# A change to a kernel

A Trainium2 kernel in raw Bass. Each change is traced through the code before it is run; then its result is given, and at the end why.

## The inputs

The reference program's inputs, by name, type and shape:

~~~text
L0_attn_x: float32 [1, 2048, 512]
L0_attn_ln1_g: float32 [512]
L0_attn_ln1_b: float32 [512]
L0_attn_ln2_g: float32 [512]
L0_attn_ln2_b: float32 [512]
L0_attn_tm_g: float32 [512]
L0_attn_tm_b: float32 [512]
L0_attn_time_decay: float32 [512]
L0_attn_time_first: float32 [512]
L0_attn_Wk: float32 [512, 512]
L0_attn_Wv: float32 [512, 512]
L0_attn_Wr: float32 [512, 512]
L0_attn_Wo: float32 [512, 512]
L0_attn_bo: float32 [512]
L0_attn_cm_g: float32 [512]
L0_attn_cm_b: float32 [512]
L0_attn_Wck: float32 [512, 2048]
L0_attn_Wcv: float32 [2048, 512]
L0_attn_Wcr: float32 [512, 512]
L0_ffn_gate_w: float32 [512, 32]
L0_ffn_e_bias: float32 [32]
L0_ffn_Wu: float32 [32, 512, 256]
L0_ffn_Wd: float32 [32, 256, 512]
L0_ffn_Wsu: float32 [512, 1024]
L0_ffn_Wsd: float32 [1024, 512]
~~~

## The kernel

This version passes the check below. Parts that the changes do not touch are left out, as marked.

~~~python
import concourse.bass as bass
from concourse import mybir
from contextlib import ExitStack
F = mybir.dt.float32
R = mybir.dt.float32r
HALF = mybir.dt.float16
I32 = mybir.dt.int32
U32 = mybir.dt.uint32
ALU = mybir.AluOpType
ACT = mybir.ActivationFunctionType
AX = mybir.AxisListType.X
P = 128
T, H = 2048, 512
NT = T // P
BT = 4
NB = NT // BT
BLK = BT * P
# ... lines 18 to 20 left out
SI = 1024
NSI = SI // P
# ... lines 23 to 25 left out
SLOT_TILES = T * TOPK // P + E
GROUP = 12
GROUP_MUL, GROUP_SHIFT = (1 << 17) // GROUP + 1, 17
PACK = 6
OWNER_BITS = 5
assert E == 1 << OWNER_BITS and SLOT_TILES % GROUP == 0 and GROUP % 4 == 0
assert all(n * GROUP_MUL >> GROUP_SHIFT == n // GROUP and n * GROUP_MUL < 1 << 24 for n in range(SLOT_TILES))
KB = 1024
SBUF0 = 16512
class Steps:
    def __init__(self, engine, sem, base=0):
        self.engine, self.sem, self.base, self.k = engine, sem, base, 0
    def do(self, instruction):
        self.k += 1
        instruction.then_inc(self.sem, 1)
        return self.k
    def sync(self, apart=False):
        (wait_apart if apart else type(self.engine).wait_ge)(self.engine, self.sem, self.base + self.k)
def wait_apart(engine, sem, value):
    engine.wait_ge(sem, value)
    engine.nop(nofuse=True)
def program(nc, a, out, scratch):
    ctx = ExitStack()
    sem_names = {}
    def sem(name):
        if name not in sem_names:
            sem_names[name] = ctx.enter_context(nc.semaphore(name))
        return sem_names[name]
    def at(name, shape, dt, kb):
        return nc.alloc_sbuf_tensor_at(name, shape, dt, offset=SBUF0 + int(kb * KB))
    with ctx:
        z_d = scratch("z_d", [T, H])
# ... lines 58 to 64 stand in the diff
        open_rows = shx_d[T - BLK:T].rearrange("(n p) (u d) -> p n u d", p=P, u=2)
        ident = at("ident", [P, P], F, 200.5)
        onesq = at("onesq", [P, P], F, 201)
        sbc = at("sbc", [P, H], F, 201.5)
        tf = at("tf", [P, C], F, 203.5)
        ages = at("ages", [P, NT], F, 203.5625)
        mean0 = at("mean0", [P, NT], F, 203.625)
        rstd0 = at("rstd0", [P, NT], F, 203.6875)
        zrow = at("zrow", [P, H], HALF, 203.75)
        nsc = at("nsc", [P, 16, BT], F, 204.75)
        nsci = at("nsci", [P, 2, BT], I32, 205)
        bns = at("bns", [P, BT, 6], F, 205.0625)
        bna = at("bna", [P, BT, 2], F, 205.1875)
        tri = at("tri", [P, P], HALF, 205.25)
        ones16 = at("ones16", [P, P], HALF, 205.5)
        wck = [[at(f"wck_{s}{q}", [P, C, BLK], R, 32 * n + 8 * q) for q in range(4)] for n, s in enumerate(("hi", "lo"))]
        wcr = [at(f"wcr_{s}", [P, C, H], R, 64 + 8 * n) for n, s in enumerate(("hi", "lo"))]
        g1b = at("g1b", [P, 2, H], F, 196.5)
        tdb = at("tdb", [P, H], F, 182)
        bob = at("bob", [P, H], F, 205.75)
        wo = at("wo", [P, C, H], F, 8)
        dec = at("dec", [P, 8, H], F, 16)
        pv = at("pv", [P, C, H], F, 16)
        tmp0 = at("tmp0", [P, BT, H], F, 24)
        xq = at("xq", [P, 8, H], F, 48)
        wv = at("wv", [P, C, H], F, 120)
        ages_row = at("ages_row", [P, T], F, 128)
        unused = at("unused", [P, T], F, 172.5)
        xs = at("xs", [P, C, BLK + 1], F, 186)
        mix = [[at(f"mix_{s}{n}", [P, C, BLK], R, kb) for s, kb in zip(("hi", "lo"), kbs)]
               for n, kbs in enumerate(((136, 144), (128, 172.5)))]
        wr = [at(f"wr_{s}", [P, C, H], R, kb) for s, kb in (("hi", 152.5), ("lo", 164.5))]
        wcv = [[at(f"wcv_{s}{n}", [P, C, H], R, kb) for s, kb in zip(("hi", "lo"), kbs)]
               for n, kbs in enumerate(((80, 88), (128, 172.5)))]
        mx = [at(f"mx{n}", [P, C, BLK], F, kb) for n, kb in enumerate((144, 172.5))]
        raws = {name: at(f"raw_{name}", [P, C, H], F, kb) for name, kb in (
# ... lines 101 to 103 left out
        zo = [at(f"zo{n}", [P, H], F, kb) for n, kb in enumerate((162.5, 194.5))]
        chain_f = at("chain_f", [P, 3, 12], F, 184)
        chain_i = at("chain_i", [P, 2, 12], I32, 184.25)
        tm_g, tm_b, decay, tf_g, om_g, tf_b, dsum, dwb, vm = (at(name, [P, C], F, 184.5 + n / 32) for n, name in enumerate(
# ... lines 108 to 110 left out
        bns0, bns1 = (at(name, [P, 4, 6], F, 185 + n / 4) for n, name in enumerate(("bns0", "bns1")))
        bna0, bna1 = (at(name, [P, 4, 2], F, 185.125 + n / 4) for n, name in enumerate(("bna0", "bna1")))
# ... lines 113 to 117 left out
        xcT = [at(f"xcT_{s}", [P, C, BLK + 1], R, 136 + 8.0625 * n) for n, s in enumerate(("hi", "lo"))]
        rc = at("rc", [P, BT, H], F, 152.5)
        ra = at("ra", [P, 2, BLK], F, 160.5)
        ksp = [at(f"ksp_{s}", [P, 2, BLK], R, 164.5 + 4 * n) for n, s in enumerate(("hi", "lo"))]
        hT = [at(f"hT_{c}", [P, 2, BLK], R, kb) for c, kb in enumerate((172.5, 176.5, 196, 186))]
# ... lines 123 to 128 left out
        wsu = [at(f"wsu_{s}", [P, C, SI], R, 16 * n) for n, s in enumerate(("hi", "lo"))]
        hT3 = at("hT3", [P, 2, C, BLK], R, 96)
        wsd = [at(f"wsd_{s}", [P, NSI, H], R, 32 + 16 * n) for n, s in enumerate(("hi", "lo"))]
# ... lines 132 to 134 left out
        big = [at(f"big{n}", [P, NT, E], F, kb) for n, kb in enumerate((186, 188, 190, 192, 196, 198))]
# ... lines 136 to 141 left out
        token = at("token", [P, NT], F, 181.375)
        four = at("four", [P, NT], F, 181.4375)
        before = at("before", [P, GROUPS, GROUPS], F, 181.5)
        top8 = at("top8", [P, NT, 8], F, 181.5625)
        ebias = at("ebias", [P, E], F, 200)
        small = at("small", [P, 8, NT * GROUPS], F, 182.1875)
        smi = at("smi", [P, 2, NT * GROUPS], I32, 184.1875)
        slot_i = at("slot_i", [P, TOPK, NT], I32, 184.6875)
        share = at("share", [P, NT, E], F, 158.5)
        ends_i = at("ends_i", [P, E], I32, 185.1875)
        owner_i = at("owner_i", [P, SLOT_TILES], I32, 185.3125)
        passes_i = at("passes_i", [P, 2], I32, 185.6875)
        rows_i = at("rows_i", [P, SLOT_TILES + GROUP], I32, 94.875)
        spare = at("spare", [P, SLOT_TILES], F, 207)
        hot_f = at("hot_f", [P, NT, SLOT_TILES], HALF, 194)
        WSLOTS = 8
        w8 = at("w8", [P, WSLOTS, C * EI + EI // P * H], F, 96)
        wu8, wd8 = w8[:, :, 0:C * EI], w8[:, :, C * EI:]
        XRING, YRING = 12, 6
        xg = [at(f"xg{n}", [P, H + E], F, 201 if n == XRING - 1 else 2.125 * (n % 6) + (185.75 if n < 6 else 80))
              for n in range(XRING)]
        xT4 = at("xT4", [P, 2, C * P], F, 180.5)
        a4 = at("a4", [P, 2, EI], F, 203.125)
        wus = [at(f"wus{n}", [P, C * EI], F, kb) for n, kb in enumerate((90.625, 160.5))]
        aT4 = at("aT4", [P, 2, 2, EI], R, 164.5)
        yo = [at(f"yo{n}", [P, H], F, kb) for n, kb in enumerate((172.5, 174.5, 176.5, 178.5, 198.5, 205.125))]
        wd_hi = [at(f"wd_hi{n}", [P, EI // P * H], R, kb) for n, kb in enumerate((72, 64, 168.5))]
        wd_lo = [at(f"wd_lo{n}", [P, EI // P * H], R, kb) for n, kb in enumerate((68, 76))]
# ... lines 170 to 177 stand in the diff
        def rsqrt_of(dve, st, v, y, half, magic, t):
            st.do(nc.vector.tensor_scalar(half, v.bitcast(I32), 1, None, ALU.logical_shift_right))
            st.sync()
            st.do(nc.vector.tensor_scalar(magic, half, -1.0, float(0x5F3759DF), ALU.mult, ALU.add))
            guess = magic.bitcast(F)
            for _ in range(3):
                st.sync()
                st.do(nc.vector.scalar_tensor_tensor(out=t, in0=guess, scalar=-0.5, in1=guess, op0=ALU.mult, op1=ALU.mult))
                st.sync()
                st.do(nc.vector.tensor_tensor(t, t, v, ALU.mult))
                st.sync()
                st.do(nc.vector.scalar_tensor_tensor(out=y, in0=t, scalar=1.5, in1=guess, op0=ALU.add, op1=ALU.mult))
                guess = y
            st.sync()
        def rsqrt(dve, st, v, y):
            rsqrt_of(dve, st, v, y, nsci[:, 0], nsci[:, 1], nsc[:, 15])
        STATS_STEPS = 2 * BT + 1
        def stats(dve, st, src, eps):
            for j in range(BT):
                st.do(nc.vector.bn_stats(bns[:, j], src[:, j]))
            st.sync(apart=True)
            for j in range(BT):
                st.do(nc.vector.bn_aggr(bna[:, j], bns[:, j]))
            st.sync()
            st.do(nc.vector.tensor_scalar(nsc[:, 1], bna[:, :, 1], eps, None, ALU.add))
            st.sync()
        SETS = ((0, 1), (2, 3, 4, 5), (6, 7, 8, 9), (10, 11, 12, 13), (14, 15))
        f1_flat = f1[:].rearrange("p a j d -> p (a j) d")
# ... lines 206 to 222 left out
        def dve_lo(dve, name):
            hi, lo = SPLITS[name]
            dve.wait_ge(sem("whi"), split_count(name))
            nc.vector.tensor_tensor(flat(lo), flat(raws[name]), flat(hi), ALU.subtract).then_inc(sem("wlo"), 1)
        def dve_params(dve, st):
# ... lines 228 to 231 left out
            st.do(nc.vector.tensor_tensor(om_g[:], tm_g[:], tf_g[:], ALU.subtract))
            st.do(nc.vector.tensor_copy(xs[:, :, 0:1], tf_b[:].unsqueeze(2)))
# ... lines 234 to 238 left out
        def dve_set(dve, st, g, middle=None):
# ... lines 240 to 243 left out
            for k, tile in enumerate(prev):
                st.do(nc.vector.bn_stats(bns1[:, k], xt(tile)))
            for k, tile in enumerate(cur):
                if tile == 1:
                    dve.wait_ge(sem("x1_in"), 16)
                elif tile % 2 == 0:
                    dve.wait_ge(sem(f"part_in{tile // 2}"), 16)
# ... lines 251 to 272 left out
            if cur:
# ... lines 274 to 276 left out
                for k, tile in enumerate(cur):
                    st.do(nc.vector.scalar_tensor_tensor(out=xt(tile), in0=xt(tile), scalar=bna0[:, k, 0:1],
                                                         in1=g1b[:, 0], op0=ALU.subtract, op1=ALU.mult))
# ... lines 280 to 282 left out
                for k, tile in enumerate(cur):
# ... lines 284 to 297 left out
        def pool_mix_lo(pool, b):
            hi, lo = mix[b % 2]
            for c in range(C):
                pool.wait_ge(sem("mixhi_in"), b * C + c + 1)
                nc.gpsimd.tensor_tensor(lo[:, c], mx[b % 2][:, c], hi[:, c], ALU.subtract).then_inc(sem("mixlo_in"), 1)
# ... lines 303 to 367 left out
        def stage1_scalar(act):
            for n, v in enumerate(("ln1_g", "ln1_b")):
# ... lines 370 to 428 left out
        def stage1_gpsimd(pool):
            nc.gpsimd.iota(ages[:], [[-P, NT]], base=T - 1, channel_multiplier=-1,
                           allow_small_or_imprecise_dtypes=True).then_inc(sem("ages_in"), 1)
            nc.gpsimd.iota(ages_row[:], [[1, T]], base=0, channel_multiplier=0,
# ... lines 433 to 435 left out
            nc.gpsimd.memset(zrow[:], 0.0).then_inc(sem("cst"), 1)
# ... lines 437 to 475 left out
        def pe_beta(pe):
            pe.wait_ge(sem("wv_in"), 16)
            pe.wait_ge(sem("pt_in"), 16 * 4)
            for h in range(C):
                for c in range(C):
                    i = nc.tensor.matmul(bank[7][:, h * P:(h + 1) * P], wv[:, c, h * P:(h + 1) * P],
                                         tm_b[:, c:c + 1].to_broadcast([P, P]),
# ... lines 483 to 526 left out
        def split_product(dst, lhs, rhs, n):
            parts = [(0, 0), (0, 1), (1, 0)]
            for c in range(n):
                for k, (l, r) in enumerate(parts):
# ... lines 531 to 541 left out
        def sp_raw(sp, name, rows):
            sp.dma_start(raws[name][:], rows).then_inc(sem(raw_loaded(name)[0]), 16)
        def sp_x(sp, n):
            sp.dma_start((f1_flat if n < 4 else xq[:])[:, 2 * (n % 4):2 * (n % 4) + 2], x_pairs[n]).then_inc(sem(f"part_in{n}"), 16)
# ... lines 546 to 558 left out
        def stage1_sync(sp):
# ... lines 560 to 563 left out
            for name, credit in (("u_in", 4), ("h_st", 16), ("kc_free", 2), ("klo_in", 2), ("vc_done", 2),
# ... lines 565 to 582 left out
            for n, v in enumerate(("ln2_g", "ln2_b", "cm_g", "cm_b")):
# ... lines 584 to 605 left out
        def xx(b, j):
            return f1[:, bass.ds(b & 1, 1), j].rearrange("p a d -> p (a d)")
        def dve_front_x(dve, b, x0=tmp):
            st = Steps(dve, sem("front_dve"), b * FRONT - (0 if isinstance(b, int) and b == 0 else BT))
            wait_apart(dve, sem("x2_in"), 32 if isinstance(b, int) else 16 * b + 16)
            if not isinstance(b, int):
                wait_apart(dve, sem("ht_st"), 16 * C * (b - 1) + 16)
                wait_apart(dve, sem("lg_in"), b - 1)
            for j in range(BT):
                st.do(nc.vector.tensor_scalar(x0[:, j], xx(b, j), mean0[:, bass.ds(b * BT + j, 1)],
                                              rstd0[:, bass.ds(b * BT + j, 1)], ALU.subtract, ALU.mult))
            return st
        def dve_front(dve, b, st=None, x0=tmp, before=()):
            if st is None:
                st = dve_front_x(dve, b)
            opening = isinstance(b, int) and b == 0
# ... lines 622 to 635 left out
            for n in (0, 2):
# ... lines 637 to 641 left out
                for j in range(BT):
                    st.do(nc.vector.scalar_tensor_tensor(out=to[:, j], in0=src[:, j], scalar=bna[:, j, 0:1],
                                                         in1=g2b[:, n], op0=ALU.subtract, op1=ALU.mult))
# ... lines 645 to 653 left out
        def dve_lo_xc(dve, b, first=False):
            for c in range(C):
                dve.wait_ge(sem("hiT_in"), b * C + c + 1)
                nc.vector.tensor_tensor(xcT[1][:, c, 1:BLK + 1], bank[TURNED[-1][c] if first else 6 + c % 2][:], xcT[0][:, c, 1:BLK + 1],
                                        ALU.subtract).then_inc(sem("loT_in"), 1)
# ... lines 659 to 663 left out
        def dve_tail_b(dve, b):
# ... lines 665 to 669 left out
            stats(dve, st, f1[:, bass.ds(b & 1, 1)].rearrange("p a j d -> p (a j) d"), EPS_OUT)
            rsqrt(dve, st, nsc[:, 1], nsc[:, 2])
            for j in range(BT):
                nc.vector.tensor_scalar(hb[:, j], xx(b, j), bna[:, j, 0:1], nsc[:, 2, j:j + 1],
                                        ALU.subtract, ALU.mult).then_inc(sem("h_in"), 1)
            dve.wait_ge(sem("h_in"), b * BT + BT)
            assert st.k == TAIL, (st.k, TAIL)
        def dve_lo_h(dve, b):
            for c in range(C):
                dve.wait_ge(sem("hiTH_in"), b * C + c + 1)
                nc.vector.tensor_tensor(hT[c][:, 1], bank[6 + c % 2][:], hT[c][:, 0],
                                        ALU.subtract).then_inc(sem("loTH_in"), 1)
        def stage2_vector(dve, front):
# ... lines 683 to 692 left out
            nc.vector.tensor_tensor(gw[:, :, 1], gwf[:], gw[:, :, 0], ALU.subtract).then_inc(sem("gwlo"), 1)
# ... lines 694 to 737 left out
        def act_inner_up(act, n, i, kc):
            act.wait_ge(sem("kc_in"), n + 1)
            act.wait_ge(sem("klo_in"), n + 1)
            nc.scalar.activation(ra[:, i % 2], bank[kc + i % 2][:], ACT.Relu).then_inc(sem("kc_free"), 1)
            act.wait_ge(sem("kc_free"), n + 3)
            nc.scalar.activation(ra[:, i % 2], ra[:, i % 2], ACT.Square).then_inc(sem("sq"), 1)
        def act_inner_hi(act, n, i):
            act.wait_ge(sem("sq"), n + 1)
            act.wait_ge(sem("vc_done"), n + 1)
            nc.scalar.activation(ksp[0][:, i % 2], ra[:, i % 2], ACT.Copy).then_inc(sem("khi_in"), 1)
# ... lines 748 to 758 left out
        def act_router_behind(act, b, i):
# ... lines 760 to 762 left out
            if i == TH_AT + 2:
                wait_apart(act, sem("tsc_in"), b + 1)
                nc.scalar.activation(scores[:, bass.ds(b * BT, BT)].rearrange("p j e -> p (j e)"), bank[6][:, 0:BT * E],
                                     ACT.Sigmoid).then_inc(sem("sc_in"), 1)
        EARLY = {0: "wcv2", 1: "wck1", 2: "wck2", 3: "wck3", 5: "wcv3"}
        def act_block2(act, b, first=False, last=False):
# ... lines 769 to 779 left out
        def stage2_scalar(act):
# ... lines 781 to 784 left out
            act_block2(act, NB - 1, last=True)
        def pool_inner(pool, n, i):
            pool.wait_ge(sem("khi_in"), n + 1)
            nc.gpsimd.tensor_tensor(ksp[1][:, i % 2], ra[:, i % 2], ksp[0][:, i % 2],
                                    ALU.subtract).then_inc(sem("klo_in"), 1)
        def stage2_gpsimd(pool):
            with pool.Fori(0, NB) as b:
                for i in range(NCI):
                    pool_inner(pool, b * NCI + i, i)
# ... lines 794 to 797 left out
        def pe_inner_down(pe, n, i, last, rhs, to=0, rows=range(BT)):
            pe.wait_ge(sem("klo_in"), n + 3)
            for j in rows:
                for k, (l, r) in enumerate(((0, 0), (0, 1), (1, 0))):
                    m = nc.tensor.matmul(bank[to + j][:], ksp[l][:, i % 2, j * P:(j + 1) * P], rhs(r),
                                         start=i == 0 and k == 0, stop=i == last and k == 2)
                if to and i == last:
                    m.then_inc(sem("sum3"), 1)
            if not (to and i == last) and rows[-1] == BT - 1:
# ... lines 807 to 849 left out
        def pe_turn_xc(pe, b, c):
            opening = isinstance(b, int) and b == 0
            rows = tmp0 if opening else f2
# ... lines 853 to 859 left out
            for j in range(BT):
                m = nc.tensor.transpose(to[:, j * P:(j + 1) * P], rows[:, j, c * P:(c + 1) * P], ident[:])
            m.then_inc(sem("trT_in"), 1)
        def pe_block2(pe, b, first=False, last=False):
# ... lines 864 to 871 left out
            def down(i, rows=range(BT)):
# ... lines 873 to 875 left out
                pe_inner_down(pe, b * NCI + i, i, NCI - 1, lambda s: vring[:, i % 4, s * H:(s + 1) * H], rows=rows)
# ... lines 877 to 882 left out
            for i in (NCI - 2, NCI - 1):
                if not last:
# ... lines 885 to 888 left out
        def stage2_tensor(pe):
# ... lines 890 to 894 left out
            pe_block2(pe, NB - 1, last=True)
        hT_rows = hT_d.rearrange("b p s c t -> b c p s t")
        def sp_tail2(sp, b):
            wait_apart(sp, sem("xp_in"), b * BT + BT)
            sp.dma_start(xp_rows[bass.ds(b, 1)].rearrange("a p j d -> p (a j) d"),
                         f1[:, bass.ds(b & 1, 1)].rearrange("p a j d -> p (a j) d")).then_inc(sem("xp_st"), 16)
            wait_apart(sp, sem("h_in"), b * BT + BT)
            sp.dma_start(h_rows[bass.ds(b, 1)].rearrange("a p j d -> p (a j) d"), hb[:]).then_inc(sem("h_st"), 16)
        def sp_hT(sp, b):
            for c in range(C):
                wait_apart(sp, sem("loTH_in"), 8 + b * C + c + 1)
                sp.dma_start(hT_rows[bass.ds(b, 1), c].rearrange("a p s t -> p (a s) t"),
                             hT[c][:].bitcast(F)).then_inc(sem("ht_st"), 16)
        def sp_block2(sp, b, first=False, last=False):
# ... lines 909 to 915 left out
            if not last:
# ... lines 917 to 919 left out
                sp.dma_start(f2[:], z_rows[bass.ds(b + 1, 1)].rearrange("a p j d -> p (a j) d")).then_inc(sem("zl_in"), 16)
            for i in range(4):
                ring(i)
            if not first:
                sp_tail2(sp, b - 1)
                if not last:
                    wait_apart(sp, sem("xp_st"), 16 * b)
                    sp.dma_start(f1[:, bass.ds((b + 1) & 1, 1)].rearrange("p a j d -> p (a j) d"),
                                 x_rows[bass.ds(b + 1, 1)].rearrange("a p j d -> p (a j) d")).then_inc(sem("x2_in"), 16)
# ... lines 929 to 940 left out
        def stage2_sync(sp):
# ... lines 942 to 945 left out
            sp_block2(sp, NB - 1, last=True)
        N3 = NB * NCI
        def pe_block3(pe, b, router=False, between={}):
            pe.wait_ge(sem("hb_in"), 16 * b + 16)
            def down(i, rows=range(BT)):
# ... lines 951 to 956 left out
                pe_inner_down(pe, N3 + b * NSI + i, i, NSI - 1, lambda s: wsd[s][:, i], rows=rows)
            rhs = lambda s, c: hTb[:, bass.ds(b & 1, 1), s, c].rearrange("p a t -> p (a t)")
            def up(i):
                pe.wait_ge(sem(f"wsu_lo{i // 4}"), i % 4 // 2 + 1)
                pe_inner_up(pe, N3 + b * NSI + i, i, wsu, rhs)
            for i in range(NSI):
                pe_inner(pe, NB - 1, i, N3 + b * NSI + i, up, down, router, NB * BT)
# ... lines 964 to 967 left out
            down(NSI - 2)
            down(NSI - 1)
# ... lines 970 to 997 left out
        def lo3(engine, ops, *parts):
            for which, k in parts:
                engine.wait_ge(sem("w3hi"), ORDER3.index((which, k)) + 1)
                hi, src = part3(0, which, k)
                ops.tensor_tensor(part3(1, which, k)[0], src, hi, ALU.subtract).then_inc(sem(f"ws{which}_lo{k // 2}"), 1)
        LATE3 = {2: 4, 3: 5, 4: 6, 5: 7}
        def act_block3(act, b, router=False, last=False):
            for i in range(NSI):
                act_inner(act, N3 + b * NSI + i, i, NB - 1 if router else None)
# ... lines 1007 to 1010 left out
            if not last:
                act_rows3(act, b, router)
        def act_rows3(act, b, router=False):
            act.wait_ge(sem("vc_done"), 2 + N3 + (b + 1) * NSI)
# ... lines 1015 to 1019 left out
        def stage3_scalar(act):
# ... lines 1021 to 1023 left out
            act_block3(act, 2, last=True)
        def pool_numbers(pool):
# ... lines 1026 to 1030 left out
            nc.gpsimd.iota(spare[:], [[0, SLOT_TILES // 2], [P, 2]], base=T + 1, channel_multiplier=1,
# ... lines 1032 to 1036 left out
        def pool_block3(pool, b, first=False, last=False):
            for i in range(NSI):
                pool_inner(pool, N3 + b * NSI + i, i)
# ... lines 1040 to 1043 left out
                if last and i == NSI - 2:
                    first_gathers(pool, 0, 3)
            if last:
                first_gathers(pool, 3, XRING - 3)
        def stage3_gpsimd(pool):
            pool_block3(pool, 0, first=True)
            pool_block3(pool, 1)
            pool_block3(pool, NB - 2, last=True)
# ... lines 1052 to 1061 left out
        wu_rows = a["L0_ffn_Wu"].rearrange("e (c p) i -> e p c i", p=P)
        wd_rows = a["L0_ffn_Wd"].rearrange("e (c p) i -> e p c i", p=P)
        def load_up(sp, e, s):
            sp.dma_start(wu8[:, s].rearrange("p (c n) -> p c n", c=C),
                         wu_rows[bass.ds(e, 1)].rearrange("a p c i -> p (a c) i")).then_inc(sem(f"w4_in{s % 4}"), 16)
        def load_down(sp, e, s):
            sp.dma_start(wd8[:, s].rearrange("p (c n) -> p c n", n=H),
                         wd_rows[bass.ds(e, 1)].rearrange("a p c i -> p (a c) i")).then_inc(sem(f"w4_in{s % 4}"), 16)
        def load(sp, e, s):
            load_up(sp, e, s)
            load_down(sp, e, s)
        def landed(sp, r, s):
            wait_apart(sp, sem(f"w4_in{s}"), 32 * r + 32)
            sp.sem_inc(sem("win"), 1)
        def first_experts(sp):
            sp.wait_ge(sem("wsu_lo1"), 2)
            sp.wait_ge(sem("wsd_lo1"), 2)
            sp.wait_ge(sem("lg_in"), NB)
            sp.wait_ge(sem("xp_st"), 16 * NB)
            for s in range(4):
                load(sp, s, s)
        def second_experts(sp):
            for s in range(4):
                landed(sp, 0, s)
            for s in range(4, WSLOTS - 1):
                load(sp, s, s)
        def eighth_expert(sp):
            sp.wait_ge(sem("rows_in"), 1)
            sp.wait_ge(sem("share_st"), 16)
# ... lines 1091 to 1096 stand in the diff
            sp.wait_ge(sem("ht_st"), 16 * C + 16)
            sp.wait_ge(sem("rcp_in"), NB * BT)
            sp_hTb(sp, 0)
            sp_raw3(sp, 2)
            sp_tail2(sp, NB - 1)
            sp_raw3(sp, 3)
            sp_hT(sp, NB - 1)
            sp.wait_ge(sem("hb_in"), 16)
            sp.wait_ge(sem("vc_done"), 2 + N3)
            sp_hTb(sp, 1)
            for n in range(BT):
                for u in range(2):
                    sp.dma_start(open_rows[:, n, u], zrow[:].bitcast(F)).then_inc(sem("spare_st"), 16)
            for b in range(NB - 1):
                if b == 0:
                    sp.wait_ge(sem("kc_in"), N3 + NSI)
                    sp.wait_ge(sem("hb_in"), 16 * 2)
                    sp_hTb(sp, 2)
                if b == 1:
                    first_experts(sp)
                    sp.wait_ge(sem("share_in"), 1)
                    sp.wait_ge(sem("h_st"), 16 * NB + 16)
                    sp.dma_start(share_rows, share[:]).then_inc(sem("share_st"), 16)
                    second_experts(sp)
                if b == 2:
                    eighth_expert(sp)
                sp.wait_ge(sem("sh_in"), (b + 1) * BT)
                sp.dma_start(shx_rows[b], so[:]).then_inc(sem("bs_st"), 16)
        def routing_vector(dve):
# ... lines 1126 to 1136 left out
            per_tile = lambda m: m.unsqueeze(2).to_broadcast([P, NT, E])
            tt(sfc, sc, ebias[:].unsqueeze(1).to_broadcast([P, NT, E]), ALU.add)
# ... lines 1139 to 1152 left out
            other, own = gs.unsqueeze(2).to_broadcast(shape4), gs.unsqueeze(3).to_broadcast(shape4)
# ... lines 1154 to 1158 left out
            tt(eq4, eq4, before[:].unsqueeze(1).to_broadcast(shape4), ALU.mult)
# ... lines 1160 to 1163 left out
            tt(g8, g8, small[:, 1].unsqueeze(2).to_broadcast([P, NT * GROUPS, 8]), ALU.mult)
# ... lines 1165 to 1171 left out
            ones_row = onesq[:, 0:1].to_broadcast([P, NT * E])
# ... lines 1173 to 1177 left out
            tt(room, small[:, 3, 0:NT], room, ALU.subtract)
# ... lines 1179 to 1192 left out
            tt(wb, wb, per_tile(four[:]), ALU.subtract)
# ... lines 1194 to 1210 left out
            tt(first, ends, tiles_of, ALU.subtract)
# ... lines 1212 to 1214 left out
            tt(wc, wc, first.unsqueeze(1).to_broadcast([P, NT, E]), ALU.add)
# ... lines 1216 to 1226 left out
            for k in range(TOPK):
# ... lines 1228 to 1230 left out
                st.do(v.tensor_tensor(hot_p[:, k % 2], iota_p[:].unsqueeze(1).to_broadcast([P, NT, P]),
                                      col(r).unsqueeze(2).to_broadcast([P, NT, P]), ALU.is_equal))
                shape_q = [P, NT, SLOT_TILES]
                run(v.tensor_tensor(hot_f[:], iota_q[:].unsqueeze(1).to_broadcast(shape_q),
                                    col(q).unsqueeze(2).to_broadcast(shape_q), ALU.is_equal))
                v.tensor_tensor(hot_q[:, k % 2], hot_f[:], token[:].unsqueeze(2).to_broadcast(shape_q),
                                ALU.mult).then_inc(sem("hot_in"), 1)
                dve.wait_ge(sem("hot_in"), k + 1)
            for m in range(SLOT_TILES // E):
                sh = [P, E, E]
                run(v.tensor_tensor(cmp4[:], ends.unsqueeze(1).to_broadcast(sh),
                                    iota_q[:, m * E:(m + 1) * E].unsqueeze(2).to_broadcast(sh), ALU.is_le))
# ... lines 1243 to 1260 left out
            filled, row = (small[:, n:n + 2].rearrange("p a b -> p (a b)")[:, 0:SLOT_TILES] for n in (0, 2))
            run(v.tensor_copy(filled, bank[6][:, 0:SLOT_TILES]))
            run(v.scalar_tensor_tensor(out=row, in0=filled, scalar=0.0, in1=spare[:], op0=ALU.is_equal, op1=ALU.mult))
            run(v.scalar_tensor_tensor(out=row, in0=filled, scalar=-1.0, in1=row, op0=ALU.add, op1=ALU.add))
            st.do(v.memset(rows_i[:, SLOT_TILES:], 0))
            st.sync()
            v.tensor_copy(rows_i[:, 0:SLOT_TILES], row).then_inc(sem("rows_in"), 1)
            for s in range(XRING):
                if s == 6:
                    dve.wait_ge(sem("kc_in"), N3 + 2 * NSI)
                v.memset(xg[s][:], 0.0).then_inc(sem("xg_zero"), 1)
        N4 = N3 + (NB - 1) * NSI
        def passes_of(engine):
            return engine.value_load(passes_i[0:1, 0:1], min_val=E // GROUP - 1, max_val=PASSES - 1)
        PASSES = SLOT_TILES // GROUP
        def owners(engine, g, n=GROUP):
            for k in range(n):
                if k % PACK == 0:
                    word = engine.value_load(owner_i[0:1, bass.ds(g + k, 1)], min_val=0,
                                             max_val=(1 << OWNER_BITS * PACK) - 1)
                yield k, (word >> OWNER_BITS * (k % PACK)) & E - 1
        def owners_apart(engine, g, n):
            for k in range(n):
                j = k % (PACK - 2)
                if j == 0:
                    word = engine.value_load(owner_i[0:1, bass.ds(g + k - 2, 1)], min_val=0,
# ... lines 1287 to 1292 left out
        def slot_of(ring, e):
            return ring[:, bass.ds(e & WSLOTS - 1, 1)].rearrange("p a n -> p (a n)")
        def wd_parts(t):
            return wd_hi[(t + 1) % 3][:], wd_lo[t % 2][:]
        def up3(pe, i):
            pe_inner_up(pe, N4 + i, i, wsu, lambda s, c: hT3[:, s, c], kc=6)
        def down3(pe, i):
            pe_inner_down(pe, N4 + i, i, NSI - 1, lambda s: wsd[s][:, i], to=2)
        def stage4_tensor(pe, down2):
            def tin(i, t, u):
                s = t % XRING
                pe.wait_ge(sem(f"xg_in{s}"), x_count(i, t))
                pe.wait_ge(sem("xt4"), GROUP * i + t + 1)
# ... lines 1306 to 1325 left out
            def step(i, t, more=True):
                g, u = GROUP * i + t, t % 2
                up(g, u)
                if more:
                    tin(i, t + 2, u)
                down(g - 2, u, t - 2)
            down2(NSI - 2)
            pe.wait_ge(sem("owner_in"), 1)
            passes = passes_of(pe)
            pe.wait_ge(sem("rows_in"), 1)
            tin(0, 0, 0)
            tin(0, 1, 1)
            down2(NSI - 1)
            pe.wait_ge(sem("kc_free"), N4 + 2)
            up(0, 0)
            tin(0, 2, 0)
            up(1, 1)
            tin(0, 3, 1)
            pe.wait_ge(sem("sh_in"), (NB - 1) * BT)
            with pe.Fori(0, PASSES - 1) as i, pe.If(i < passes):
                for k in range(GROUP):
                    step(i, 2 + k)
            n = GROUP - 2
            for k in range(n):
                step(passes, 2 + k, more=k < n - 2)
            final = GROUP * passes + GROUP - 1
            pe.wait_ge(sem("hb_in"), 16 * (NB - 1 + PIECES))
            up3(pe, 0)
            down(final - 1, 0, GROUP - 2)
            up3(pe, 1)
            down(final, 1, GROUP - 1)
            for i in range(2, NSI):
                up3(pe, i)
# ... lines 1359 to 1364 stand in the diff
                act.wait_ge(sem("u4"), g + 1)
                nc.scalar.activation(xT4[:, u], bank[6 + u][:], ACT.Copy).then_inc(sem("xt4"), 1)
            def relu(g, u):
                act.wait_ge(sem("u4"), g + 3)
                act.wait_ge(sem("al4"), g + 1)
                nc.scalar.activation(a4[:, u], bank[4 + u][:, 0:EI], ACT.Relu).then_inc(sem("r4"), 1)
            def a_hi(g, u):
                act.wait_ge(sem("s4"), g + 1)
                act.wait_ge(sem("d4"), g + 1)
                nc.scalar.activation(aT4[:, u, 0], a4[:, u], ACT.Copy).then_inc(sem("ah4"), 1)
            def w_hi(g, t, e):
                if not (isinstance(g, int) and g < 3):
                    act.wait_ge(sem("d4"), g)
                wait_apart(act, sem("win"), e + 1)
                nc.scalar.activation(wd_parts(t)[0], slot_of(wd8, e), ACT.Copy).then_inc(sem("wh4"), 1)
            def take_y(i, t, u, e, first=False):
# ... lines 1381 to 1387 stand in the diff
                g, u = GROUP * i + t, t % 2
                relu(g, u)
                if more:
                    x_in(g + 2, u)
                a_hi(g - 1, 1 - u)
                w_hi(g, t, e)
                take_y(i, t - 2, u, before, first)
            act.wait_ge(sem("owner_in"), 1)
            passes = passes_of(act)
            early = first_owners(act, YRING + 2)
            act.wait_ge(sem("kc_in"), N4)
            w_hi(0, 0, early[0])
# ... lines 1400 to 1406 stand in the diff
            w_hi(1, 1, early[1])
            relu(1, 1)
            x_in(3, 1)
            act.wait_ge(sem("bs_st"), 16 * NB)
            for t in range(2, YRING + 2):
                step(0, t, early[t - 2], early[t], first=True)
            with act.Fori(0, PASSES - 1) as i, act.If(i < passes):
                for k, before, e in owners_apart(act, GROUP * i + YRING + 2, GROUP):
                    step(i, YRING + 2 + k, before, e)
            n = GROUP - YRING - 2
            for k, before, e in owners_apart(act, GROUP * passes + YRING + 2, n + 2):
                t = YRING + 2 + k
                if k < n:
                    step(passes, t, before, e, more=k < n - 2)
                else:
                    if k == n:
                        a_hi(GROUP * passes + GROUP - 1, 1)
                    act_inner_up(act, N4 + k - n, k - n, kc=6)
                    take_y(passes, t - 2, t % 2, before)
                    act_inner_hi(act, N4 + k - n, k - n)
        def stage4_vector(dve):
            def w_copy(t, e):
                wait_apart(dve, sem("win"), e + 1)
                nc.vector.tensor_copy(wus[t % 2][:], slot_of(wu8, e)).then_inc(sem("wc4"), 1)
            def square4(g, u):
                dve.wait_ge(sem("r4"), g + 3)
                nc.vector.tensor_tensor(a4[:, u], a4[:, u], a4[:, u], ALU.mult).then_inc(sem("s4"), 1)
            def a_lo(g, u):
                dve.wait_ge(sem("ah4"), g + 1)
                nc.vector.tensor_tensor(aT4[:, u, 1], a4[:, u], aT4[:, u, 0], ALU.subtract).then_inc(sem("al4"), 1)
            def w_lo(g, t, e):
                hi, lo = wd_parts(t)
                dve.wait_ge(sem("d4"), g + 1)
                dve.wait_ge(sem("wh4"), g + 1)
                nc.vector.tensor_tensor(lo, slot_of(wd8, e), hi, ALU.subtract).then_inc(sem("wl4"), 1)
            def step(g, t, e, ahead, more=True):
                square4(g, t % 2)
                if more:
                    w_copy(t, ahead)
                a_lo(g - 1, 1 - t % 2)
                w_lo(g, t, e)
            dve.wait_ge(sem("owner_in"), 1)
            passes = passes_of(dve)
            early = first_owners(dve, 4)
            w_copy(0, early[0])
            w_lo(0, 0, early[0])
            dve.wait_ge(sem("klo_in"), N4 + 2)
            w_copy(1, early[1])
            square4(0, 0)
            w_copy(2, early[2])
            square4(1, 1)
            w_copy(3, early[3])
            a_lo(0, 0)
            w_lo(1, 1, early[1])
            with dve.Fori(0, PASSES - 1) as i, dve.If(i < passes):
                for k, e, ahead in owners_apart(dve, GROUP * i + 4, GROUP):
                    step(GROUP * i + 2 + k, 2 + k, e, ahead)
            rest, n = GROUP * passes, GROUP - 2
# ... lines 1465 to 1470 stand in the diff
                                    in_offset=bass.IndirectOffsetOnAxis(ap=row.bitcast(U32), axis=0),
                                    bounds_check=T - 1, oob_is_err=False).then_inc(sem(f"xg_in{t % XRING}"), 16)
        def first_gathers(pool, first, n):
            if first == 0:
                pool.wait_ge(sem("rows_in"), 1)
                pool.wait_ge(sem("h_st"), 16 * NB + 16)
                pool.wait_ge(sem("share_st"), 16)
            for t in range(first, first + n):
                pool.wait_ge(sem("xg_zero"), t + 1)
                gather(pool, t, rows_i[:, t:t + 1])
        def stage4_gpsimd(pool):
# ... lines 1482 to 1491 stand in the diff
                nc.gpsimd.tensor_copy(tile[:, at:at + n], rows_i[:, bass.ds(first, n)]).then_inc(sem(name), 1)
            def landed_rows(i, first):
                for s in range(first, first + HALF_PASS):
                    wait_apart(pool, sem(f"xg_in{s}"), x_count(i, s))
            def first_pass():
                for k in range(GROUP):
                    add_rows(0, k, rows_i[:, k:k + 1])
                    gather(pool, k, rows_i[:, GROUP + k:GROUP + k + 1])
                    if k == HALF_PASS:
                        for n in range(2):
                            copy_rows(idc, "idc_in", HALF_PASS * n, HALF_PASS, 2 * GROUP + HALF_PASS * n)
                            copy_rows(idy, "idy_in", HALF_PASS * n, HALF_PASS, GROUP + HALF_PASS * n)
            def whole_pass(i, last=False):
                for k in range(GROUP):
                    if k in (0, HALF_PASS):
                        if not last:
                            wait_apart(pool, sem("idc_in"), 2 * i + k // HALF_PASS)
                        wait_apart(pool, sem("idy_in"), 2 * i + k // HALF_PASS)
                    if k == 3:
                        copy_rows(idy, "idy_in", HALF_PASS, HALF_PASS, GROUP * i + HALF_PASS)
                        if not last:
                            landed_rows(i, HALF_PASS)
                            copy_rows(idc, "idc_in", HALF_PASS, HALF_PASS, GROUP * i + GROUP + HALF_PASS)
                    if k == 9 and not last:
# ... lines 1516 to 1528 stand in the diff
            with pool.Fori(1, PASSES - 1) as i, pool.If(i < passes):
                whole_pass(i)
            whole_pass(passes, last=True)
        def stage4_sync(sp):
            sp.wait_ge(sem("owner_in"), 1)
            with sp.Fori(1, E // WSLOTS) as r:
                for s in range(WSLOTS):
                    end = sp.value_load(ends_i[0:1, bass.ds(WSLOTS * r + s - WSLOTS, 1)], min_val=1, max_val=SLOT_TILES)
                    wait_apart(sp, sem("u4"), end + 2)
                    landed(sp, 2 * r + s // 4 - 1, s % 4)
                    load_up(sp, WSLOTS * r + s, s)
                    wait_apart(sp, sem("d4"), end + 2)
                    load_down(sp, WSLOTS * r + s, s)
            for s in range(4):
                landed(sp, E // 4 - 1, s)
            end = sp.value_load(ends_i[0:1, E - WSLOTS + 1:E - WSLOTS + 2], min_val=1, max_val=SLOT_TILES)
            for n in range(PIECES):
                wait_apart(sp, sem("d4"), end + 2 + 2 * n)
                s, c = n // 2, slice(n % 2 * 2, n % 2 * 2 + 2)
                sp.dma_start(hT3[:, s, c].bitcast(F), hT_d[NB - 1][:, s, c]).then_inc(sem("hb_in"), 16)
        part_rows = lambda m: m[0:T - BLK].rearrange("(p n r) d -> p n (r d)", p=P, n=PARTS)
# ... lines 1550 to 1559 stand in the diff
                sp.dma_start(part_rows(out[0])[:, n], last[0][:, n]).then_inc(sem("o_st"), 16)
            for j in range(BT):
                sp.wait_ge(sem("o5"), PARTS + 1 + j + 1)
                sp.dma_start(rest_rows(out[0])[:, j], rest[0][:, j]).then_inc(sem("o_st"), 16)
# ... lines 1564 to 1572 stand in the diff
                dve.wait_ge(sem("sum3"), j + 1)
                nc.vector.tensor_tensor(rest[0][:, j], rest[0][:, j], bank[2 + j][:], ALU.add).then_inc(sem("o5"), 1)
        def stage5_scalar(act):
# ... lines 1576 to 1582 stand in the diff
            stage1_sync(sp)
            stage2_sync(sp)
            stage3_sync(sp)
            stage4_sync(sp)
            stage5_sync(sp)
        @block.gpsimd
        def _(pool):
            stage1_gpsimd(pool)
            stage2_gpsimd(pool)
            stage3_gpsimd(pool)
            stage4_gpsimd(pool)
            stage5_gpsimd(pool)
        @block.scalar
        def _(act):
            stage1_scalar(act)
            stage2_scalar(act)
            stage3_scalar(act)
            stage4_scalar(act)
            stage5_scalar(act)
        @block.vector
        def _(dve):
            front = stage1_vector(dve)
            stage2_vector(dve, front)
            routing_vector(dve)
            stage4_vector(dve)
            stage5_vector(dve)
        @block.tensor
        def _(pe):
            stage1_tensor(pe)
# ... lines 1612 to 1614 left out
def kernel(**inputs):
# ... lines 1616 to 1625 left out
    out = nc.dram_tensor("out", (1, T, H), _mybir.dt.float32, kind="ExternalOutput").ap()
# ... lines 1627 to 1629 left out
~~~

## The check

Each version is built for the chip and then run in the instruction-level simulator with its race detector on. The run must end, and the outputs must be finite and agree with the reference within bounds. A version can fail by a data race, a semaphore race, a deadlock, NaN or inf, wrong values, a read of memory that it has not written, or a refusal by the build. The simulator fills memory that was never written with NaN and refuses most reads of bytes that still belong to an earlier tile.

## Change 1, to the kernel above

~~~diff
--- before.py
+++ after.py
@@ -58,7 +58,8 @@
         wcv_d = scratch("wcv_d", [NCI, P, 2 * H])
         h_d = scratch("h_d", [T, H + E])
         hT_d = scratch("hT_d", [NB, P, 2, C, BLK])
-        res_d, shx_d = (scratch(name, [T + 2 * P, H]) for name in ("res_d", "shx_d"))
+        SUMS = 3
+        res_d, shx_d, add_d = sums = [scratch(name, [T + 2 * P, H]) for name in ("res_d", "shx_d", "add_d")]
         z_rows, xp_rows, h_rows = (m.rearrange("(b j p) d -> b p j d", j=BT, p=P) for m in (z_d, res_d[0:T], h_d[:, 0:H]))
         share_rows = h_d[:, H:H + E].rearrange("(n p) e -> p n e", p=P)
         shx_rows = shx_d[0:T].rearrange("(b j p) d -> b p j d", j=BT, p=P)
@@ -170,8 +171,8 @@
         idc = at("idc", [P, GROUP], I32, 94.625)
         idy = at("idy", [P, GROUP], I32, 94.75)
         PARTS = 6
-        last = [at(f"last{n}", [P, PARTS, 2 * H], F, kb) for n, kb in enumerate((112, 136))]
-        rest = [at(f"rest{n}", [P, BT, H], F, kb) for n, kb in enumerate((64, 72))]
+        last = [at(f"last{n}", [P, PARTS, 2 * H], F, kb) for n, kb in enumerate((112, 172.5, 136))]
+        rest = [at(f"rest{n}", [P, BT, H], F, kb) for n, kb in enumerate((64, 72, 80))]
         bank = [ctx.enter_context(nc.psum_tensor(f"bank{i}", [P, 512], F)) for i in range(8)]
         block = ctx.enter_context(nc.Block())
         RSQRT_STEPS = 2 + 9
@@ -1091,6 +1092,8 @@
             load(sp, WSLOTS - 1, WSLOTS - 1)
         def stage3_sync(sp):
             sp.dma_start(ebias[:], a["L0_ffn_e_bias"].partition_broadcast(P)).then_inc(sem("eb_in"), 16)
+            zero = zrow[:].bitcast(F).unsqueeze(1).to_broadcast([P, 2 * NT, H // 2])
+            sp.dma_start(add_d[0:T].rearrange("(p n) (u d) -> p (n u) d", p=P, u=2), zero).then_inc(sem("spare_st"), 16)
             sp.wait_ge(sem("trT_in"), NB * C)
             sp_raw3(sp, 0)
             sp_raw3(sp, 1)
@@ -1359,6 +1362,8 @@
                 down3(pe, i - 2)
             down3(pe, NSI - 2)
             down3(pe, NSI - 1)
+        def scattered(i, k):
+            return 16 * GROUP // SUMS * i + 16 * (k // SUMS)
         def stage4_scalar(act):
             def x_in(g, u):
                 act.wait_ge(sem("t4"), g + 1)
@@ -1381,7 +1386,7 @@
                 g = GROUP * i + t
                 act.wait_ge(sem("d4"), g + 3)
                 if not first:
-                    act.wait_ge(sem(f"y_st{u}"), (g - u) * 8 - 8 * YRING + 16)
+                    act.wait_ge(sem(f"y_st{t % SUMS}"), scattered(i, t - YRING) + 16)
                 nc.scalar.activation(yo[t % YRING][:], bank[u][:], ACT.Copy,
                                      scale=xg[t % XRING][:, bass.ds(H + e, 1)]).then_inc(sem("y4"), 1)
             def step(i, t, before, e, more=True, first=False):
@@ -1400,7 +1405,7 @@
             x_in(0, 0)
             x_in(1, 1)
             act_rows3(act, NB - 2)
-            act.wait_ge(sem("spare_st"), 16 * 2 * BT)
+            act.wait_ge(sem("spare_st"), 16 * 2 * BT + 16)
             relu(0, 0)
             x_in(2, 0)
             a_hi(0, 0)
@@ -1465,6 +1470,10 @@
             for k, e, ahead in owners_apart(dve, rest + 4, n):
                 step(rest + 2 + k, 2 + k, e, ahead, more=k < n - 2)
             a_lo(rest + GROUP - 1, 1)
+            for i in range(2):
+                dve.wait_ge(sem("khi_in"), N4 + i + 1)
+                nc.vector.tensor_tensor(ksp[1][:, i % 2], ra[:, i % 2], ksp[0][:, i % 2],
+                                        ALU.subtract).then_inc(sem("klo_in"), 1)
         HALF_PASS, PIECES = GROUP // 2, 4
         def gather(pool, t, row):
             pool.indirect_dma_start(out=xg[t % XRING][:], out_offset=None, in_=h_d,
@@ -1482,10 +1491,10 @@
             def add_rows(i, k, row):
                 g = GROUP * i + k
                 wait_apart(pool, sem("y4"), g + 3)
-                u = k % 2
-                if not isinstance(g, int) or g > 1:
-                    wait_apart(pool, sem(f"y_st{u}"), (g - u) * 8)
-                pool.indirect_dma_start(out=(res_d, shx_d)[u], out_offset=bass.IndirectOffsetOnAxis(ap=row.bitcast(U32), axis=0),
+                u = k % SUMS
+                if not isinstance(g, int) or g >= SUMS:
+                    wait_apart(pool, sem(f"y_st{u}"), scattered(i, k))
+                pool.indirect_dma_start(out=sums[u], out_offset=bass.IndirectOffsetOnAxis(ap=row.bitcast(U32), axis=0),
                                         in_=yo[k % YRING][:], in_offset=None, bounds_check=T - 1, oob_is_err=False,
                                         compute_op=ALU.add).then_inc(sem(f"y_st{u}"), 16)
             def copy_rows(tile, name, at, n, first):
@@ -1516,13 +1525,11 @@
                         copy_rows(idy, "idy_in", 0, HALF_PASS, GROUP * i + GROUP)
                         landed_rows(i + 1, 0)
                         copy_rows(idc, "idc_in", 0, HALF_PASS, GROUP * i + 2 * GROUP)
-                    if last and k == GROUP - 1:
-                        pool_inner(pool, N4, 0)
                     add_rows(i, k, idy[:, k:k + 1])
                     if not last:
                         gather(pool, k, idc[:, k:k + 1])
             passes = passes_of(pool)
-            pool.wait_ge(sem("spare_st"), 16 * 2 * BT)
+            pool.wait_ge(sem("spare_st"), 16 * 2 * BT + 16)
             pool.wait_ge(sem("bs_st"), 16 * NB)
             pool.wait_ge(sem("xp_st"), 16 * NB)
             first_pass()
@@ -1550,10 +1557,11 @@
         rest_rows = lambda m: m[T - BLK:T].rearrange("(j p) d -> p j d", p=P)
         def stage5_sync(sp):
             passes = passes_of(sp)
-            for u, rows in enumerate((res_d, shx_d)):
-                wait_apart(sp, sem(f"y_st{u}"), 8 * GROUP * passes + 8 * GROUP)
+            for u, rows in enumerate(sums):
+                wait_apart(sp, sem(f"y_st{u}"), scattered(passes, GROUP))
                 for n in range(PARTS):
                     sp.dma_start(last[u][:, n], part_rows(rows)[:, n]).then_inc(sem(f"part_in{n}"), 16)
+            for u, rows in enumerate(sums):
                 sp.dma_start(rest[u][:], rest_rows(rows)).then_inc(sem(f"part_in{PARTS}"), 16)
             for n in range(PARTS):
                 sp.wait_ge(sem("o5"), n + 1)
@@ -1564,9 +1572,13 @@
             sp.wait_ge(sem("o_st"), 16 * (PARTS + BT))
         def stage5_vector(dve):
             for n in range(PARTS):
-                dve.wait_ge(sem(f"part_in{n}"), 16 + 32)
+                dve.wait_ge(sem(f"part_in{n}"), 16 + 16 * SUMS)
+                nc.vector.tensor_tensor(last[1][:, n], last[1][:, n], last[2][:, n], ALU.add).then_inc(sem("s5"), 1)
+                dve.wait_ge(sem("s5"), n + 1)
                 nc.vector.tensor_tensor(last[0][:, n], last[0][:, n], last[1][:, n], ALU.add).then_inc(sem("o5"), 1)
-            dve.wait_ge(sem(f"part_in{PARTS}"), 16 + 32)
+            dve.wait_ge(sem(f"part_in{PARTS}"), 16 + 16 * SUMS)
+            nc.vector.tensor_tensor(rest[1][:], rest[1][:], rest[2][:], ALU.add).then_inc(sem("s5"), 1)
+            dve.wait_ge(sem("s5"), PARTS + 1)
             nc.vector.tensor_tensor(rest[0][:], rest[0][:], rest[1][:], ALU.add).then_inc(sem("o5"), 1)
             dve.wait_ge(sem("o5"), PARTS + 1)
             for j in range(BT):
@@ -1576,7 +1588,8 @@
             for i in range(2, NSI):
                 act_inner(act, N4 + i, i, kc=6)
         def stage5_gpsimd(pool):
-            for i in range(1, NSI):
+            pool.wait_ge(sem("klo_in"), 2 + N4 + 2)
+            for i in range(2, NSI):
                 pool_inner(pool, N4 + i, i)
         @block.sync
         def _(sp):
~~~

### Trace

1. The hunks in order:
 - A third DRAM sum `add_d` joins `res_d` and `shx_d`; `SUMS = 3`.
 - `last` becomes three buffers at 112, 172.5 and 136; `rest` becomes three at 64, 72 and 80.
 - `stage3_sync` zeroes `add_d[0:T]` from `zrow`, on `spare_st`.
 - `scattered(i, k)` is new. `take_y` waits on `y_st{t % SUMS}`, and the `spare_st` wait on ScalarE grows by 16.
 - VectorE gains two `ksp[1]` subtractions, on `khi_in` and `klo_in`.
 - `add_rows` rotates over three sums. Pool loses `pool_inner(pool, N4, 0)`, and its `spare_st` wait grows by 16.
 - `stage5_sync` loads three `last` buffers, then three `rest` buffers.
 - `stage5_vector` adds in two steps with the new semaphore `s5`.
 - `stage5_gpsimd` waits for `klo_in` and starts at 2.

2. Zeroing. `zrow` is 512 fp16, so its bitcast is 256 fp32, broadcast to [128, 32, 256]. The destination `(p n) (u d) -> p (n u) d` has n=16, u=2, d=256: the same shape, with n step 512 and u step 256, which merge. Each element is named once. Can the later `a4` (203.125–205.125) overwrite `zrow` (203.75–204.75) too early? ScalarE's first `relu` follows `spare_st` ≥ 16·8+16 = 144, the sum of the eight `open_rows` stores and this DMA. Pool waits for 144 before its first add, so `add_d` is zero by then. Rows from T up are never read, and `bounds_check=T - 1` drops them. The `zrow` memset is Pool's in stage 1, and stage 2's stores depend on later Pool work. This closes.

3. Scatter counts. `scattered(i,k) = 64·i + 16·(k//3)`.
 - k=0,1,2 of pass 0 are the first on each sum, with no wait.
 - k=3 waits for `y_st0` ≥ 16. k=11 of pass p waits for `y_st2` ≥ 64p+48, which is exactly its predecessors on that sum.
 - The final SP wait is 64p+64.

 On one sum each scatter therefore follows the full completion of the previous one, so no shared count can be filled early.

4. `yo` reuse. `take_y` at t=6 waits for `y_st0` ≥ 16, which is k=0. At t=17 it waits for `y_st2` ≥ 64i+48+16, which is k=11. Six is a multiple of three, so t and t−6 share a semaphore. The buffer's previous scatter is always the one waited for. Closed.

5. The inner product's low halves. Does VectorE deadlock on `khi_in`? It runs `a_lo(rest + GROUP - 1, 1)` first, which `a_hi` at `k == n` feeds. ScalarE then does `act_inner_up(0)`, `take_y` for 10, `act_inner_hi(0)`, and the same for 1 and 11. PE runs up3(0), down(10), up3(1), down(11), none of which needs the new `klo_in`. VectorE then raises `klo_in` from N4+2 to N4+4, the value Pool awaits. The two engines' increments are thus ordered.

 `ksp[1]` (168.5–172.5) is also `wd_hi[2]`, which holds tile 10's part since (10+1)%3 = 2. `act_inner_hi(0)` comes after `take_y(10)`, whose `d4` wait follows down(10). Operands are SBUF on all partitions, legal for VectorE. Closed.

6. `last` sizes: 6·1024·4 = 24 KiB each, so `last[0]` is 112–136, `last[1]` 172.5–196.5 and `last[2]` 136–160. `rest` is 8 KiB each: 64–72, 72–80, 80–88. The `rest` loads follow all three final `y_st` waits, so `wd_hi`, `wd_lo` and `xg6`–`xg9` are finished with.

7. `last[0]` covers `w8` slots 2–4 (8 KiB each from 96). It is loaded after `y_st0` completes, whose last scatter is k=9. Could tile 10 or 11 still read experts 26–28? `ends_i` is loaded with `min_val=1`; if each expert owns a tile, as the existing schedule suggests, experts 29–31 take the last three and 28 ends by tile 8. The lines that set the counts are left out. `last[2]`, slots 5–7, waits for `y_st2`, whose last scatter is k=11, so every weight read is over.

8. `last[1]` is loaded after `y_st0` and `y_st1` only. What lies in 172.5–196.5?
 - `xT4` (180.5–184.5): `up(11)` precedes `down(10)` on PE, which precedes `take_y(10)` and scatter 10. Closed.
 - `owner_i` and `passes_i`: last loaded before tile 10's result. Closed.
 - `xg0`–`xg5`: last read for tiles 0–5. Closed.
 - `yo0` 172.5, `yo1` 174.5, `yo2` 176.5, `yo3` 178.5, 2 KiB each.

9. The last readers of those four in the final pass, from `in_=yo[k % YRING][:]` with `u = k % SUMS`:
 - `yo0`: k=6, on `y_st0`, awaited.
 - `yo1`: k=7, on `y_st1`, awaited.
 - `yo3`: k=9, on `y_st0`, awaited.
 - `yo2`: k=8, u = 2, on `y_st2`, not awaited before the u=1 loads.

 `last[1][:, 1]` spans 176.5–180.5, so it writes `yo2`'s bytes 176.5–178.5.

10. Is scatter 8 proved complete by another path? Pool's next `y_st2` wait comes before k=11, after k=10 has been issued. Scatter 10 itself waits for `y_st1` (k=7). ScalarE's last `take_y` calls wait for k=4 and k=5. SP has seen `y_st0` at k=9 and `y_st1` at k=10. No semaphore carries k=8 to the SP load.

 Does the queue order it? The Trainium skill on DMA says that within one queue of one SDMA engine a later descriptor's completion implies that earlier ones have finished reading. That would cover the chip if scatters 8 and 10 use the same engines. The same page gives the completion semaphore as the ordering an author has, and says that placing DMAs on one queue is no substitute. A detector that goes by semaphores sees a read and a write with no edge.

11. Stage 5 adds. `part_in{n}` starts at 16 and gains 48, and the wait is for 64, the full total. `s5` reaches n+1 before each second add, then 7 after the `rest` add. Each wait names the full count, and the same-engine dependence has its semaphore. Closed.

12. Counts, aliases and the moved subtractions hold. One access is left without a semaphore: SP's load of `last[1][:, 1]` over `yo[2]` while scatter k=8 may still read it. The structure of the waits gives it on every run, whatever the timing, though hardware read order may make it harmless. The forecast is a data race report, with the detector's treatment of one Pool queue as the doubt.

Verdict before the run: it fails with a data race (chance of passing: 40 in 100).

### Result

The version passed the check. It also gave the right result on a Trainium2 chip.

## Why change 1 passed

A near version failed with a data race:

~~~text
RaceCondition: Single-core race (core 0)
WRITE(rest0_218) without proper synchronization with prior op READ(wd_lo0_211) which is PE instruction #4418, but this WRITE is only synchronized with PE instructions through #4404. The current op is SDMA packets on HWDGE queue of SP (qSPDynamicHW) engines 0,1,2,3,4,5,6,7,8,9,10,11,12,13,14,15 (#245 on engine 0).
Prior Instruction I-10141 :  PE Matmult out=[dt.float32@bank0_set:[[512, 128], [1, 512]]] in=[dt.float32r@wd_lo0_211_set:[[1024, 128], [1, 512]], dt.float32r@aT4_201_set:[[1024, 128], [1, 128]]] start_tensor_calc=False stop_tensor_calc=False tile_size=(128, 128) tile_position=(0, 0) 
[cut]
~~~

From that version to this one:

~~~diff
--- before.py
+++ after.py
@@ -172,5 +172,5 @@
         idy = at("idy", [P, GROUP], I32, 94.75)
         PARTS = 6
-        last = [at(f"last{n}", [P, PARTS, 2 * H], F, kb) for n, kb in enumerate((112, 136, 172.5))]
+        last = [at(f"last{n}", [P, PARTS, 2 * H], F, kb) for n, kb in enumerate((112, 172.5, 136))]
         rest = [at(f"rest{n}", [P, BT, H], F, kb) for n, kb in enumerate((64, 72, 80))]
         bank = [ctx.enter_context(nc.psum_tensor(f"bank{i}", [P, 512], F)) for i in range(8)]
@@ -1562,4 +1562,5 @@
                 for n in range(PARTS):
                     sp.dma_start(last[u][:, n], part_rows(rows)[:, n]).then_inc(sem(f"part_in{n}"), 16)
+            for u, rows in enumerate(sums):
                 sp.dma_start(rest[u][:], rest_rows(rows)).then_inc(sem(f"part_in{PARTS}"), 16)
             for n in range(PARTS):
~~~

The closest place is `last[1]` at 172.5, loaded after `y_st0` and `y_st1` only. Its second part overwrites `yo[2]`, which scatter k=8 reads. Scatter k=10 is issued later from the same Pool queue, has the same shape, and must complete before `wait_apart(sp, sem(f"y_st{u}"), scattered(passes, GROUP))` passes for u=1. The DMA page says that within one queue of one SDMA engine a later descriptor's completion means earlier ones have finished reading. Only a read of `yo[2]` is at stake, so that likely is the order that holds; no line names it.

The near version loaded `rest[0]` (64–72) inside the first loop, after `y_st0` alone, whose last scatter is k=9. `wd_lo[0]` sits at 68 and, by `wd_lo[t % 2]`, serves tile 10. The message names that pair: the write of rest0 against a PE read of wd_lo0. The second `for u, rows in enumerate(sums):` puts every `rest` load behind all three waits, so tiles 10 and 11 are done.

The swap puts `last[2]` on 136–160, weight slots 5–7, behind `y_st2` and its k=11. At 136 the near version's `last[1]` waited only for k=10, while tile 11 might still read its weights: a likely second race, not run alone.

The trace in hindsight. Steps 10 and 12 went wrong. Step 10 stated the deciding rule, that a later descriptor's completion on one queue of one engine means earlier ones "have finished reading", then set it aside with "A detector that goes by semaphores sees a read and a write with no edge". That model of the detector was assumed. The page's warning against relying on one queue concerns a DMA that needs an earlier DMA's write to have landed; here only the earlier read of `yo[2]` matters.

The printed `add_rows` issues every scatter with `pool.indirect_dma_start` and the same `yo[k % YRING][:]` shape, so k=8 and k=10 very probably use the same engines. Step 12 then called it a race "on every run" although step 10 had the order in hand.

Steps 6 and 7 were right about the `rest` loads and `last[2]`, the places the near version's lines concern. The other counts in the trace hold.

To carry over. When a buffer is reloaded before its last reader's own semaphore is awaited, ask whether that reader is a DMA and whether a later DMA of the same queue and engines has been awaited: this orders the earlier read.
